# A change to a kernel

A Trainium2 kernel in raw Bass. Each change is traced through the code before it is run; then its result is given, and at the end why.

## The reference

~~~python
import numpy as np
import jax
import jax.numpy as jnp
def _softmax(x, axis=-1):
    return jax.nn.softmax(x, axis=axis)
def _gelu(x):
    return jax.nn.gelu(x, approximate=True)
def _silu(x):
    return jax.nn.silu(x)
def _sigmoid(x):
    return jax.nn.sigmoid(x)
def _layernorm(x, axis=-1, eps=1e-5):
    m = jnp.mean(x, axis=axis, keepdims=True)
    v = jnp.var(x, axis=axis, keepdims=True)
    return (x - m) / jnp.sqrt(v + eps)
def _scatter_add(tgt, idx, src, axis=0):
    return tgt.at[idx].add(src)
def _segment_sum(src, seg, n):
    return jax.ops.segment_sum(src, seg, n)
kernel_name = 'mk_adj_resnorm_d1_adj_512_8852c8'
def setup_inputs(seed: int = 0):
    np.random.seed(seed)
    _w = jnp.asarray
    def _rec_inputs():
        import jax
        import jax.numpy as jnp
        _gk = jax.random.key(seed)
        x = -0.000929 + 1 * jax.random.normal(jax.random.fold_in(_gk, 1), (8, 2048, 512), jnp.float32)
        _a = jax.random.bernoulli(jax.random.fold_in(_gk, 2), 0.0078125, (2048, 2048))
        adj = _a.astype(jnp.int32)
        return x, adj
    x, adj = _rec_inputs()
    def _L0_gnn_setup():
        import jax, jax.numpy as jnp
        import numpy as np
        B, K, DIN, DOUT = (32, 64, 512, 512)
        key = jax.random.key(seed)
        k1, k2, k3, k4 = jax.random.split(key, 4)
        x = jax.random.normal(k1, (B, K, DIN), dtype=jnp.float32)
        adj = jax.random.randint(k2, (K, K), 0, 2, dtype=jnp.int32)
        W = jax.random.normal(k3, (DOUT, 2 * DIN), dtype=jnp.float32) * 0.02
        b = jax.random.normal(k4, (DOUT,), dtype=jnp.float32) * 0.02
        return {'x': x, 'adj': adj, 'W': W, 'b': b}
    _L0_gnn_all = _L0_gnn_setup()
    _L0_gnn_in = {k: v for k, v in _L0_gnn_all.items() if k in ('W', 'b', )}
    del _L0_gnn_all
    return {
        "x": x,
        "adj": adj,
        "L0_gnn_W": _L0_gnn_in["W"],
        "L0_gnn_b": _L0_gnn_in["b"],
    }
def reference(x, adj, L0_gnn_W, L0_gnn_b):
    import jax
    import jax.numpy as jnp
    def _L0_gnn_ref(x, adj, W, b):
        import jax, jax.numpy as jnp
        import numpy as np
        B, K, DIN, DOUT = (32, 64, 512, 512)
        Din = x.shape[-1]
        Wi, Wj = (W[:, :Din], W[:, Din:])
        mi = jnp.einsum('bkd,od->bko', x, Wi)
        mj = jnp.einsum('bkd,od->bko', x, Wj)
        a = adj.astype(x.dtype)
        deg = a.sum(axis=1)
        out = deg[None, :, None] * (mi + b) + jnp.einsum('ij,bjo->bio', a, mj)
        return out
    x = _layernorm(x + _L0_gnn_ref(x, adj, L0_gnn_W, L0_gnn_b), axis=-1)
    return x
_drawn_inputs = setup_inputs
def setup_inputs(seed=0):
    import zlib
    import numpy as np
    out = dict(_drawn_inputs(seed))
    spreads = {}
    factors = {}
    for name, (base, spread) in spreads.items():
        noise = np.random.default_rng([zlib.crc32(name.encode()), seed]).standard_normal(out[name].shape)
        drawn = base * np.exp(spread * noise) if base else spread * noise
        out[name] = jnp.asarray(drawn.astype(out[name].dtype))
    for name, factor in factors.items():
        out[name] = (out[name] * factor).astype(out[name].dtype)
    return out
~~~

## The kernel

This version passes the check below.

~~~python
import concourse.bass as bass
from concourse import mybir
from contextlib import ExitStack
def bass_adj_resnorm(nc, x, adj, W, b, out):
    fp32 = mybir.dt.float32
    fp32r = mybir.dt.float32r
    bf16 = mybir.dt.bfloat16
    i32 = mybir.dt.int32
    u32 = mybir.dt.uint32
    i8 = mybir.dt.int8
    ALU = mybir.AluOpType
    ACT = mybir.ActivationFunctionType
    NB, N, D = x.shape
    DO = W.shape[0]
    P = 128
    NT = N // P
    DK = D // P
    OT = DO // P
    GT = 4
    NG = NT // GT
    NP = NT // 2
    HALF = NT // 2
    LN = 7
    EPS = 1e-5
    HI_BITS = 0xFFFFF000
    x_pairs = x.rearrange("b (q s p) d -> (b q) p s d", s=2, p=P)
    out_pairs = out.rearrange("b (q s p) d -> (b q) p s d", s=2, p=P)
    adj_tiles = adj.rearrange("(t p) n -> t p n", p=P)
    w_rows = W.rearrange("(t p) d -> p t d", p=P)
    ctx = ExitStack()
    with ctx:
        def sb(name, shape, dt):
            return ctx.enter_context(nc.sbuf_tensor(name, shape, dt))
        def pb(name):
            return ctx.enter_context(nc.psum_tensor(name, [P, 512], fp32))
        def sem(name):
            return ctx.enter_context(nc.semaphore(name))
        adjT8 = sb("adjT8", [P, NT, NT, P], i8)
        adjT = [sb(f"adjT{s}", [P, NT, P], fp32r) for s in range(2)]
        mj_hi = sb("mj_hi", [P, NT, DO], fp32r)
        mj_lo = sb("mj_lo", [P, NT, DO], fp32r)
        r = sb("r", [P, NT, DO], fp32)
        WT = sb("WT", [P, 2 * DK, DO], fp32)
        x_in = [sb(f"x_in{s}", [P, 2, D], fp32) for s in range(2)]
        xT = [sb(f"xT{s}", [P, DK, P], fp32) for s in range(2)]
        mj_top = [sb(f"mj_top{s}", [P, DO], fp32) for s in range(2)]
        stage = sb("stage", [P, OT, 2 * D], fp32)
        adj_in = [stage[:, 2 * s:2 * s + 2, :].rearrange("p t d -> p (t d)").bitcast(i32) for s in range(2)]
        adj_bf = [sb(f"adj_bf{s}", [P, N], bf16) for s in range(2)]
        bias = sb("bias", [P, DO], fp32)
        deg = sb("deg", [P, NT], fp32)
        ident = sb("ident", [P, P], fp32)
        ident_bf = sb("ident_bf", [P, P], bf16)
        stats = sb("stats", [P, 6], fp32)
        mean_var = sb("mean_var", [P, 2], fp32)
        var_eps = sb("var_eps", [P, 1], fp32)
        std = sb("std", [P, 1], fp32)
        inv0 = sb("inv0", [P, 1], fp32)
        newton = sb("newton", [P, 2], fp32)
        inv_std = sb("inv_std", [P, 1], fp32)
        xT_ps = [pb(f"xT_ps{s}") for s in range(2)]
        mj_ps = [pb(f"mj_ps{s}") for s in range(2)]
        mi_ps = [pb(f"mi_ps{s}") for s in range(2)]
        agg_ps = [pb(f"agg_ps{s}") for s in range(2)]
        adjT_ps = [a[:, :].bitcast(bf16) for a in agg_ps]
        wT_ps = [mi_ps[0], mi_ps[1], agg_ps[0], agg_ps[1]]
        x_loaded = [sem(f"x_loaded{s}") for s in range(2)]
        w_loaded = [sem("wi_loaded"), sem("wj_loaded")]
        b_loaded = sem("b_loaded")
        adj_loaded = [sem(f"adj_loaded{s}") for s in range(2)]
        out_stored = sem("out_stored")
        zeroed = sem("zeroed")
        ident_ready = sem("ident_ready")
        wT_in_psum = sem("wT_in_psum")
        wT_even = sem("wT_even")
        wT_odd = sem("wT_odd")
        xT_in_psum = sem("xT_in_psum")
        xT_ready = sem("xT_ready")
        mj_ready = sem("mj_ready")
        mi_ready = sem("mi_ready")
        top_ready = sem("top_ready")
        hi_ready = sem("hi_ready")
        lo_ready = sem("lo_ready")
        mib_ready = sem("mib_ready")
        r_ready = sem("r_ready")
        adj_cast = sem("adj_cast")
        adjT_in_psum = sem("adjT_in_psum")
        adjT8_ready = sem("adjT8_ready")
        adjT_ready = sem("adjT_ready")
        agg_ready = sem("agg_ready")
        sum_ready = sem("sum_ready")
        ln_step = sem("ln_step")
        std_ready = sem("std_ready")
        norm_ready = sem("norm_ready")
        block = ctx.enter_context(nc.Block())
        def over_batches(eng, batch):
            batch(0)
            with eng.Fori(1, NB - 1) as bt:
                batch(bt)
            batch(NB - 1)
        def over_groups(eng, bt, group, last_apart=True):
            first = 0
            if isinstance(bt, int) and bt == 0:
                group(0)
                first = 1
            end = NG - 1 if last_apart else NG
            with eng.Fori(first, end) as g:
                group(g)
            if last_apart:
                group(NG - 1)
        def known(*v):
            return all(isinstance(a, int) for a in v)
        @block.sync
        def _(sp):
            def load_pair(q, slot):
                sp.dma_start(x_in[slot][:, :, :], x_pairs[q]).then_inc(x_loaded[slot], 16)
            def load_next(q, slot):
                sp.wait_ge(r_ready, 2 * (q - 1))
                load_pair(q, slot)
            def load_adj(t, slot):
                sp.wait_ge(adj_cast, t - 1)
                sp.dma_start(adj_in[slot], adj_tiles[t]).then_inc(adj_loaded[slot], 16)
            load_pair(0, 0)
            sp.dma_start(stage[:, :, D:], w_rows[:, :, D:]).then_inc(w_loaded[1], 16)
            sp.dma_start(stage[:, :, :D], w_rows[:, :, :D]).then_inc(w_loaded[0], 16)
            sp.dma_start(bias[:, :], b.partition_broadcast(P)).then_inc(b_loaded, 16)
            load_pair(1, 1)
            sp.wait_ge(wT_in_psum, 2 * DK)
            for slot in range(2):
                sp.dma_start(adj_in[slot], adj_tiles[slot]).then_inc(adj_loaded[slot], 16)
            def batch(bt):
                if known(bt) and bt == 0:
                    load_adj(2, 0)
                    load_adj(3, 1)
                    with sp.Fori(1, NG) as g:
                        for s in range(2):
                            load_next(2 * g + s, s)
                            for u in range(2):
                                load_adj(4 * g + 2 * s + u, u)
                else:
                    with sp.Fori(1, NG) as g:
                        for s in range(2):
                            load_next(NP * bt + 2 * g + s, s)
                if not (known(bt) and bt == NB - 1):
                    for s in range(2):
                        load_next(NP * bt + NP + s, s)
                with sp.Fori(0, NP) as k:
                    sp.wait_ge(norm_ready, NT * bt + 2 * k + 2)
                    sp.dma_start(out_pairs[NP * bt + k], r[:, bass.ds(2 * k, 2), :]).then_inc(out_stored, 16)
            over_batches(sp, batch)
            sp.wait_ge(out_stored, 16 * NP * NB)
        @block.gpsimd
        def _(pool):
            for m in (ident, ident_bf):
                pool.memset(m[:, :], 0.0).then_inc(zeroed, 1)
            pool.wait_ge(zeroed, 2)
            for m in (ident, ident_bf):
                pool.affine_select(out=m[:, :], in_=m[:, :], compare_op=ALU.not_equal, fill=1.0, base=0,
                                   pattern=[[-1, P]], channel_multiplier=1).then_inc(ident_ready, 1)
        @block.tensor
        def _(pe):
            def transpose_x(n, u, slot_value):
                if u % 2 == 0:
                    pe.wait_ge(x_loaded[u // 2], slot_value)
                for k in range(DK):
                    last = nc.tensor.transpose(xT_ps[u % 2][:, k * P:(k + 1) * P],
                                               x_in[u // 2][:, u % 2, k * P:(k + 1) * P], ident[:, :])
                last.then_inc(xT_in_psum, 1)
            def transpose_w(half):
                pe.wait_ge(w_loaded[half], 16)
                for k in range(DK):
                    if half == 0:
                        pe.wait_ge(wT_odd if k % 2 else wT_even, k // 2 + 1)
                    for t in range(OT):
                        last = nc.tensor.transpose(wT_ps[k][:, t * P:(t + 1) * P],
                                                   stage[:, t, half * D + k * P:half * D + (k + 1) * P],
                                                   ident[:, :])
                    last.then_inc(wT_in_psum, 1)
            def transpose_adj(t):
                pe.wait_ge(adj_cast, t + 1)
                for h in range(2):
                    if not (known(t) and t == 0):
                        pe.wait_ge(adjT8_ready, 2 * t - 1 + h)
                    for c in range(HALF):
                        j = h * HALF + c
                        last = nc.tensor.transpose(adjT_ps[h][:, c * P:(c + 1) * P],
                                                   adj_bf[t_slot[0]][:, j * P:(j + 1) * P], ident_bf[:, :])
                    last.then_inc(adjT_in_psum, 1)
            t_slot = [0]
            def project(n, s, dst, half, free, ready, wait_free):
                if wait_free:
                    pe.wait_ge(free, n - 1)
                for k in range(DK):
                    last = nc.tensor.matmul(dst[s][:, :], xT[s][:, k, :], WT[:, half * DK + k, :],
                                            start=(k == 0), stop=(k == DK - 1))
                last.then_inc(ready, 1)
            def aggregate(bt, i, s, first, wait_free):
                m = NT * bt + i
                if wait_free:
                    pe.wait_ge(sum_ready, m - 1)
                pe.wait_ge(adjT_ready, m + 1)
                for j in range(NT):
                    if first and j >= NT - 2:
                        n = NT * bt + j
                        pe.wait_ge(hi_ready, n + 1)
                        pe.wait_ge(lo_ready, n + 1)
                    for part in (mj_hi, mj_lo):
                        last = nc.tensor.matmul(agg_ps[s][:, :], adjT[s][:, j, :], part[:, j, :],
                                                start=(j == 0 and part is mj_hi),
                                                stop=(j == NT - 1 and part is mj_lo))
                last.then_inc(agg_ready, 1)
            def batch(bt):
                zero = known(bt) and bt == 0
                def group(g):
                    start = zero and known(g) and g == 0
                    end = known(g) and g == NG - 1
                    for u in range(GT):
                        n = NT * bt + GT * g + u
                        if not (end and u == GT - 1):
                            v = (u + 1) % GT
                            pair = NG * bt + g + (1 if v == 0 else 0)
                            transpose_x(n + 1, v, 16 * (pair + 1))
                        pe.wait_ge(xT_ready, n + 1)
                        if start and u == 0:
                            pe.wait_ge(wT_even, DK // 2)
                            pe.wait_ge(wT_odd, DK // 2)
                        project(n, u % 2, mj_ps, 1, lo_ready, mj_ready, not (start and u < 2))
                        if start and u == 0:
                            transpose_w(0)
                            pe.wait_ge(wT_even, DK)
                            pe.wait_ge(wT_odd, DK)
                        project(n, u % 2, mi_ps, 0, r_ready, mi_ready, not (start and u < 2))
                        if zero and not (start and u == 0):
                            t_slot[0] = (u - 1) % 2
                            transpose_adj(GT * g + u - 1)
                over_groups(pe, bt, group)
                if zero:
                    t_slot[0] = (NT - 1) % 2
                    transpose_adj(NT - 1)
                    pe.wait_ge(adjT8_ready, 2 * NT)
                for i in range(2):
                    aggregate(bt, i, i, i == 0, not (zero))
                with pe.Fori(1, NP - 1) as k:
                    for i in range(2):
                        aggregate(bt, 2 * k + i, i, False, True)
                if not (known(bt) and bt == NB - 1):
                    transpose_x(NT * bt + NT, 0, 16 * (NG * bt + NG + 1))
                for i in range(2):
                    aggregate(bt, NT - 2 + i, i, False, True)
            pe.wait_ge(ident_ready, 2)
            transpose_x(0, 0, 16)
            transpose_w(1)
            over_batches(pe, batch)
        @block.scalar
        def _(act):
            def copy_wT(half, k):
                act.wait_ge(wT_in_psum, (1 - half) * DK + k + 1)
                nc.scalar.activation(WT[:, half * DK + k, :], wT_ps[k][:, :], ACT.Copy).then_inc(wT_even, 1)
            def copy_xT(n, s, wait_free):
                if wait_free:
                    act.wait_ge(mi_ready, n - 1)
                act.wait_ge(xT_in_psum, n + 1)
                nc.scalar.activation(xT[s][:, :, :].rearrange("p k i -> p (k i)"), xT_ps[s][:, :],
                                     ACT.Copy).then_inc(xT_ready, 1)
            def cast_adj(t, s, wait_free):
                if wait_free:
                    act.wait_ge(adjT_in_psum, 2 * t - 2)
                act.wait_ge(adj_loaded[s], 8 * (t - s) + 16)
                nc.scalar.activation(adj_bf[s][:, :], adj_in[s], ACT.Copy,
                                     accum_out=deg[:, bass.ds(t, 1)]).then_inc(adj_cast, 1)
            def copy_hi(n, t, s):
                act.wait_ge(top_ready, n + 1)
                nc.scalar.activation(mj_hi[:, bass.ds(t, 1), :].rearrange("p t d -> p (t d)"),
                                     mj_top[s][:, :], ACT.Copy).then_inc(hi_ready, 1)
            def widen_adjT(i, s):
                nc.scalar.activation(adjT[s][:, :, :].rearrange("p t i -> p (t i)"),
                                     adjT8[:, bass.ds(i, 1), :, :].rearrange("p a t i -> p (a t i)"),
                                     ACT.Copy).then_inc(adjT_ready, 1)
            def root(m):
                act.wait_ge(ln_step, LN * m + 3)
                nc.scalar.activation(std[:, :], var_eps[:, :], ACT.Sqrt).then_inc(std_ready, 1)
            def batch(bt):
                zero = known(bt) and bt == 0
                def group(g):
                    start = zero and known(g) and g == 0
                    end = known(g) and g == NG - 1
                    if end:
                        for i in range(2):
                            if zero:
                                act.wait_ge(adjT8_ready, 2 * i + 2)
                            widen_adjT(i, i)
                    for u in range(GT):
                        n = NT * bt + GT * g + u
                        if not (end and u == GT - 1):
                            copy_xT(n + 1, (u + 1) % 2, not (start and u == 0))
                        if zero:
                            cast_adj(GT * g + u, u % 2, not (start and u < 2))
                        copy_hi(n, GT * g + u, u % 2)
                over_groups(act, bt, group)
                with act.Fori(0, NP - 1) as k:
                    for i in range(2):
                        m = NT * bt + 2 * k + i
                        act.wait_ge(agg_ready, m + 1)
                        if zero:
                            act.wait_ge(adjT8_ready, 4 * k + 2 * i + 6)
                        widen_adjT(2 * k + i + 2, i)
                        root(m)
                if not (known(bt) and bt == NB - 1):
                    copy_xT(NT * bt + NT, 0, True)
                for i in range(2):
                    root(NT * bt + NT - 2 + i)
            act.wait_ge(xT_in_psum, 1)
            nc.scalar.activation(xT[0][:, :, :].rearrange("p k i -> p (k i)"), xT_ps[0][:, :],
                                 ACT.Copy).then_inc(xT_ready, 1)
            for half in (1, 0):
                for k in range(0, DK, 2):
                    copy_wT(half, k)
            over_batches(act, batch)
        @block.vector
        def _(dve):
            def copy_wT(half, k):
                dve.wait_ge(wT_in_psum, (1 - half) * DK + k + 1)
                nc.vector.tensor_copy(WT[:, half * DK + k, :], wT_ps[k][:, :]).then_inc(wT_odd, 1)
            def slot(buf, t):
                return buf[:, bass.ds(t, 1), :].rearrange("p t d -> p (t d)")
            def split_mj(n, t, s, wait_free):
                if wait_free:
                    dve.wait_ge(hi_ready, n - 1)
                dve.wait_ge(mj_ready, n + 1)
                nc.vector.tensor_scalar(mj_top[s][:, :].bitcast(u32), mj_ps[s][:, :].bitcast(u32),
                                        HI_BITS, None, ALU.bitwise_and).then_inc(top_ready, 1)
                dve.wait_ge(top_ready, n + 1)
                nc.vector.tensor_tensor(slot(mj_lo, t), mj_ps[s][:, :], mj_top[s][:, :],
                                        ALU.subtract).then_inc(lo_ready, 1)
            def residual(n, t, u):
                dve.wait_ge(mi_ready, n + 1)
                nc.vector.tensor_tensor(slot(r, t), mi_ps[u % 2][:, :], bias[:, :], ALU.add).then_inc(mib_ready, 1)
                dve.wait_ge(mib_ready, n + 1)
                nc.vector.scalar_tensor_tensor(slot(r, t), slot(r, t), deg[:, bass.ds(t, 1)],
                                               x_in[u // 2][:, u % 2, :], ALU.mult, ALU.add).then_inc(r_ready, 1)
            def copy_adjT(t):
                for h in range(2):
                    dve.wait_ge(adjT_in_psum, 2 * t + h + 1)
                    nc.vector.tensor_copy(
                        adjT8[:, bass.ds(t, 1), h * HALF:(h + 1) * HALF, :].rearrange("p a t i -> p (a t i)"),
                        adjT_ps[h]).then_inc(adjT8_ready, 1)
            def normalise(m, i, s):
                dve.wait_ge(agg_ready, m + 1)
                nc.vector.tensor_tensor(slot(r, i), agg_ps[s][:, :], slot(r, i), ALU.add).then_inc(sum_ready, 1)
                dve.drain()
                nc.vector.bn_stats(stats[:, :], slot(r, i)).then_inc(ln_step, 1)
                dve.drain()
                nc.vector.bn_aggr(mean_var[:, :], stats[:, :]).then_inc(ln_step, 1)
                dve.wait_ge(ln_step, LN * m + 2)
                nc.vector.tensor_scalar_add(var_eps[:, :], mean_var[:, 1:2], EPS).then_inc(ln_step, 1)
                dve.wait_ge(std_ready, m + 1)
                nc.vector.reciprocal(inv0[:, :], std[:, :]).then_inc(ln_step, 1)
                dve.wait_ge(ln_step, LN * m + 4)
                nc.vector.scalar_tensor_tensor(newton[:, 0:1], inv0[:, :], var_eps[:, :], inv0[:, :],
                                               ALU.mult, ALU.mult).then_inc(ln_step, 1)
                dve.wait_ge(ln_step, LN * m + 5)
                nc.vector.tensor_scalar(newton[:, 1:2], newton[:, 0:1], -0.5, 1.5,
                                        ALU.mult, ALU.add).then_inc(ln_step, 1)
                dve.wait_ge(ln_step, LN * m + 6)
                nc.vector.tensor_tensor(inv_std[:, :], inv0[:, :], newton[:, 1:2], ALU.mult).then_inc(ln_step, 1)
                dve.wait_ge(ln_step, LN * m + 7)
                nc.vector.tensor_scalar(slot(r, i), slot(r, i), mean_var[:, 0:1], inv_std[:, :],
                                        ALU.subtract, ALU.mult).then_inc(norm_ready, 1)
            def batch(bt):
                zero = known(bt) and bt == 0
                def group(g):
                    start = zero and known(g) and g == 0
                    for u in range(GT):
                        t = GT * g + u
                        n = NT * bt + t
                        split_mj(n, t, u % 2, not (start and u < 2))
                        if start and u == 0:
                            for k in range(1, DK, 2):
                                copy_wT(0, k)
                            dve.wait_ge(b_loaded, 16)
                        if zero:
                            dve.wait_ge(adj_cast, t + 1)
                        elif u == 0:
                            dve.wait_ge(out_stored, 16 * NP * bt)
                        residual(n, t, u)
                        if zero and not (start and u == 0):
                            copy_adjT(t - 1)
                over_groups(dve, bt, group, last_apart=False)
                if zero:
                    copy_adjT(NT - 1)
                with dve.Fori(0, NP) as k:
                    for i in range(2):
                        normalise(NT * bt + 2 * k + i, 2 * k + i, i)
            for k in range(1, DK, 2):
                copy_wT(1, k)
            over_batches(dve, batch)
def kernel(**inputs):
    import numpy as _np
    import concourse.bacc as _bacc
    from concourse import mybir as _mybir
    from concourse.bass_utils import run_bass_kernel_spmd as _run
    nc = _bacc.Bacc("TRN2", target_bir_lowering=False, num_devices=1)
    arrays, args = {}, []
    for name in ("x", "adj", "L0_gnn_W", "L0_gnn_b"):
        a = _np.ascontiguousarray(inputs[name])
        arrays[f"in_{name}"] = a
        args.append(nc.dram_tensor(f"in_{name}", a.shape, _mybir.dt.from_np(a.dtype), kind="ExternalInput").ap())
    shape = arrays["in_x"].shape
    args.append(nc.dram_tensor("out_0", shape, _mybir.dt.float32, kind="ExternalOutput").ap())
    bass_adj_resnorm(nc, *args)
    r = _run(nc, [arrays], core_ids=[0])
    return r.results[0]["out_0"]
~~~

## The check

Each version is built for the chip and then run in the instruction-level simulator with its race detector on. The run must end, and the outputs must be finite and agree with the reference within bounds. A version can fail by a data race, a semaphore race, a deadlock, NaN or inf, wrong values, a read of memory that it has not written, or a refusal by the build. The simulator fills memory that was never written with NaN and refuses most reads of bytes that still belong to an earlier tile.

## Change 1, to the kernel above

~~~diff
--- before.py
+++ after.py
@@ -16,6 +16,8 @@
     NT = N // P
     DK = D // P
     OT = DO // P
+    B = 32
+    Q = P // B
     GT = 4
     NG = NT // GT
     NP = NT // 2
@@ -42,7 +44,7 @@
         r = sb("r", [P, NT, DO], fp32)
         WT = sb("WT", [P, 2 * DK, DO], fp32)
         x_in = [sb(f"x_in{s}", [P, 2, D], fp32) for s in range(2)]
-        xT = [sb(f"xT{s}", [P, DK, P], fp32) for s in range(2)]
+        xT = [sb(f"xT{s}", [P, 2, DK, P], fp32) for s in range(2)]
         mj_top = [sb(f"mj_top{s}", [P, DO], fp32) for s in range(2)]
         stage = sb("stage", [P, OT, 2 * D], fp32)
         adj_in = [stage[:, 2 * s:2 * s + 2, :].rearrange("p t d -> p (t d)").bitcast(i32) for s in range(2)]
@@ -58,12 +60,12 @@
         inv0 = sb("inv0", [P, 1], fp32)
         newton = sb("newton", [P, 2], fp32)
         inv_std = sb("inv_std", [P, 1], fp32)
-        xT_ps = [pb(f"xT_ps{s}") for s in range(2)]
+        aux_ps = [pb(f"aux_ps{s}") for s in range(2)]
         mj_ps = [pb(f"mj_ps{s}") for s in range(2)]
         mi_ps = [pb(f"mi_ps{s}") for s in range(2)]
         agg_ps = [pb(f"agg_ps{s}") for s in range(2)]
-        adjT_ps = [a[:, :].bitcast(bf16) for a in agg_ps]
-        wT_ps = [mi_ps[0], mi_ps[1], agg_ps[0], agg_ps[1]]
+        wT_ps = [agg_ps[0], agg_ps[1], aux_ps[0], aux_ps[1]]
+        adjT_ps = [a[:, :].bitcast(bf16) for a in aux_ps]
         x_loaded = [sem(f"x_loaded{s}") for s in range(2)]
         w_loaded = [sem("wi_loaded"), sem("wj_loaded")]
         b_loaded = sem("b_loaded")
@@ -74,20 +76,19 @@
         wT_in_psum = sem("wT_in_psum")
         wT_even = sem("wT_even")
         wT_odd = sem("wT_odd")
-        xT_in_psum = sem("xT_in_psum")
         xT_ready = sem("xT_ready")
         mj_ready = sem("mj_ready")
         mi_ready = sem("mi_ready")
         top_ready = sem("top_ready")
         hi_ready = sem("hi_ready")
         lo_ready = sem("lo_ready")
-        mib_ready = sem("mib_ready")
         r_ready = sem("r_ready")
         adj_cast = sem("adj_cast")
         adjT_in_psum = sem("adjT_in_psum")
         adjT8_ready = sem("adjT8_ready")
         adjT_ready = sem("adjT_ready")
         agg_ready = sem("agg_ready")
+        degb_ready = sem("degb_ready")
         sum_ready = sem("sum_ready")
         ln_step = sem("ln_step")
         std_ready = sem("std_ready")
@@ -159,13 +160,6 @@
                                    pattern=[[-1, P]], channel_multiplier=1).then_inc(ident_ready, 1)
         @block.tensor
         def _(pe):
-            def transpose_x(n, u, slot_value):
-                if u % 2 == 0:
-                    pe.wait_ge(x_loaded[u // 2], slot_value)
-                for k in range(DK):
-                    last = nc.tensor.transpose(xT_ps[u % 2][:, k * P:(k + 1) * P],
-                                               x_in[u // 2][:, u % 2, k * P:(k + 1) * P], ident[:, :])
-                last.then_inc(xT_in_psum, 1)
             def transpose_w(half):
                 pe.wait_ge(w_loaded[half], 16)
                 for k in range(DK):
@@ -187,11 +181,11 @@
                                                    adj_bf[t_slot[0]][:, j * P:(j + 1) * P], ident_bf[:, :])
                     last.then_inc(adjT_in_psum, 1)
             t_slot = [0]
-            def project(n, s, dst, half, free, ready, wait_free):
+            def project(n, u, dst, half, free, ready, wait_free):
                 if wait_free:
                     pe.wait_ge(free, n - 1)
                 for k in range(DK):
-                    last = nc.tensor.matmul(dst[s][:, :], xT[s][:, k, :], WT[:, half * DK + k, :],
+                    last = nc.tensor.matmul(dst[u % 2][:, :], xT[u // 2][:, u % 2, k, :], WT[:, half * DK + k, :],
                                             start=(k == 0), stop=(k == DK - 1))
                 last.then_inc(ready, 1)
             def aggregate(bt, i, s, first, wait_free):
@@ -213,42 +207,32 @@
                 zero = known(bt) and bt == 0
                 def group(g):
                     start = zero and known(g) and g == 0
-                    end = known(g) and g == NG - 1
                     for u in range(GT):
                         n = NT * bt + GT * g + u
-                        if not (end and u == GT - 1):
-                            v = (u + 1) % GT
-                            pair = NG * bt + g + (1 if v == 0 else 0)
-                            transpose_x(n + 1, v, 16 * (pair + 1))
-                        pe.wait_ge(xT_ready, n + 1)
+                        if u % 2 == 0:
+                            pe.wait_ge(xT_ready, NP * bt + 2 * g + u // 2 + 1)
                         if start and u == 0:
                             pe.wait_ge(wT_even, DK // 2)
                             pe.wait_ge(wT_odd, DK // 2)
-                        project(n, u % 2, mj_ps, 1, lo_ready, mj_ready, not (start and u < 2))
+                        project(n, u, mj_ps, 1, lo_ready, mj_ready, not (start and u < 2))
                         if start and u == 0:
                             transpose_w(0)
                             pe.wait_ge(wT_even, DK)
                             pe.wait_ge(wT_odd, DK)
-                        project(n, u % 2, mi_ps, 0, r_ready, mi_ready, not (start and u < 2))
+                        project(n, u, mi_ps, 0, r_ready, mi_ready, not (start and u < 2))
                         if zero and not (start and u == 0):
                             t_slot[0] = (u - 1) % 2
                             transpose_adj(GT * g + u - 1)
-                over_groups(pe, bt, group)
+                over_groups(pe, bt, group, last_apart=False)
                 if zero:
                     t_slot[0] = (NT - 1) % 2
                     transpose_adj(NT - 1)
-                    pe.wait_ge(adjT8_ready, 2 * NT)
                 for i in range(2):
                     aggregate(bt, i, i, i == 0, not (zero))
-                with pe.Fori(1, NP - 1) as k:
+                with pe.Fori(1, NP) as k:
                     for i in range(2):
                         aggregate(bt, 2 * k + i, i, False, True)
-                if not (known(bt) and bt == NB - 1):
-                    transpose_x(NT * bt + NT, 0, 16 * (NG * bt + NG + 1))
-                for i in range(2):
-                    aggregate(bt, NT - 2 + i, i, False, True)
             pe.wait_ge(ident_ready, 2)
-            transpose_x(0, 0, 16)
             transpose_w(1)
             over_batches(pe, batch)
         @block.scalar
@@ -256,18 +240,18 @@
             def copy_wT(half, k):
                 act.wait_ge(wT_in_psum, (1 - half) * DK + k + 1)
                 nc.scalar.activation(WT[:, half * DK + k, :], wT_ps[k][:, :], ACT.Copy).then_inc(wT_even, 1)
-            def copy_xT(n, s, wait_free):
-                if wait_free:
-                    act.wait_ge(mi_ready, n - 1)
-                act.wait_ge(xT_in_psum, n + 1)
-                nc.scalar.activation(xT[s][:, :, :].rearrange("p k i -> p (k i)"), xT_ps[s][:, :],
-                                     ACT.Copy).then_inc(xT_ready, 1)
             def cast_adj(t, s, wait_free):
                 if wait_free:
                     act.wait_ge(adjT_in_psum, 2 * t - 2)
                 act.wait_ge(adj_loaded[s], 8 * (t - s) + 16)
                 nc.scalar.activation(adj_bf[s][:, :], adj_in[s], ACT.Copy,
                                      accum_out=deg[:, bass.ds(t, 1)]).then_inc(adj_cast, 1)
+            def copy_adjT(t):
+                for h in range(2):
+                    act.wait_ge(adjT_in_psum, 2 * t + h + 1)
+                    nc.scalar.activation(
+                        adjT8[:, bass.ds(t, 1), h * HALF:(h + 1) * HALF, :].rearrange("p a t i -> p (a t i)"),
+                        adjT_ps[h], ACT.Copy).then_inc(adjT8_ready, 1)
             def copy_hi(n, t, s):
                 act.wait_ge(top_ready, n + 1)
                 nc.scalar.activation(mj_hi[:, bass.ds(t, 1), :].rearrange("p t d -> p (t d)"),
@@ -286,32 +270,25 @@
                     end = known(g) and g == NG - 1
                     if end:
                         for i in range(2):
-                            if zero:
-                                act.wait_ge(adjT8_ready, 2 * i + 2)
                             widen_adjT(i, i)
                     for u in range(GT):
                         n = NT * bt + GT * g + u
-                        if not (end and u == GT - 1):
-                            copy_xT(n + 1, (u + 1) % 2, not (start and u == 0))
                         if zero:
                             cast_adj(GT * g + u, u % 2, not (start and u < 2))
+                            if not (start and u == 0):
+                                copy_adjT(GT * g + u - 1)
                         copy_hi(n, GT * g + u, u % 2)
                 over_groups(act, bt, group)
+                if zero:
+                    copy_adjT(NT - 1)
                 with act.Fori(0, NP - 1) as k:
                     for i in range(2):
                         m = NT * bt + 2 * k + i
                         act.wait_ge(agg_ready, m + 1)
-                        if zero:
-                            act.wait_ge(adjT8_ready, 4 * k + 2 * i + 6)
                         widen_adjT(2 * k + i + 2, i)
                         root(m)
-                if not (known(bt) and bt == NB - 1):
-                    copy_xT(NT * bt + NT, 0, True)
                 for i in range(2):
                     root(NT * bt + NT - 2 + i)
-            act.wait_ge(xT_in_psum, 1)
-            nc.scalar.activation(xT[0][:, :, :].rearrange("p k i -> p (k i)"), xT_ps[0][:, :],
-                                 ACT.Copy).then_inc(xT_ready, 1)
             for half in (1, 0):
                 for k in range(0, DK, 2):
                     copy_wT(half, k)
@@ -332,19 +309,24 @@
                 dve.wait_ge(top_ready, n + 1)
                 nc.vector.tensor_tensor(slot(mj_lo, t), mj_ps[s][:, :], mj_top[s][:, :],
                                         ALU.subtract).then_inc(lo_ready, 1)
+            def transpose_pair(q, slot, quadrants, slot_value):
+                if quadrants[0] == 0:
+                    dve.wait_ge(x_loaded[slot], slot_value)
+                for a in quadrants:
+                    blocks = x_in[slot][a * B:(a + 1) * B, :, :].rearrange("p s (k g c) -> p s k g c", g=Q, c=B)
+                    for g in range(Q):
+                        last = nc.vector.transpose(xT[slot][g * B:(g + 1) * B, :, :, a * B:(a + 1) * B],
+                                                   blocks[:, :, :, g, :])
+                if quadrants[-1] == Q - 1:
+                    last.then_inc(xT_ready, 1)
             def residual(n, t, u):
                 dve.wait_ge(mi_ready, n + 1)
-                nc.vector.tensor_tensor(slot(r, t), mi_ps[u % 2][:, :], bias[:, :], ALU.add).then_inc(mib_ready, 1)
-                dve.wait_ge(mib_ready, n + 1)
-                nc.vector.scalar_tensor_tensor(slot(r, t), slot(r, t), deg[:, bass.ds(t, 1)],
+                nc.vector.scalar_tensor_tensor(slot(r, t), mi_ps[u % 2][:, :], deg[:, bass.ds(t, 1)],
                                                x_in[u // 2][:, u % 2, :], ALU.mult, ALU.add).then_inc(r_ready, 1)
-            def copy_adjT(t):
-                for h in range(2):
-                    dve.wait_ge(adjT_in_psum, 2 * t + h + 1)
-                    nc.vector.tensor_copy(
-                        adjT8[:, bass.ds(t, 1), h * HALF:(h + 1) * HALF, :].rearrange("p a t i -> p (a t i)"),
-                        adjT_ps[h]).then_inc(adjT8_ready, 1)
             def normalise(m, i, s):
+                nc.vector.scalar_tensor_tensor(slot(r, i), bias[:, :], deg[:, bass.ds(i, 1)], slot(r, i),
+                                               ALU.mult, ALU.add).then_inc(degb_ready, 1)
+                dve.wait_ge(degb_ready, m + 1)
                 dve.wait_ge(agg_ready, m + 1)
                 nc.vector.tensor_tensor(slot(r, i), agg_ps[s][:, :], slot(r, i), ALU.add).then_inc(sum_ready, 1)
                 dve.drain()
@@ -370,27 +352,36 @@
                 zero = known(bt) and bt == 0
                 def group(g):
                     start = zero and known(g) and g == 0
+                    end = known(g) and g == NG - 1
                     for u in range(GT):
                         t = GT * g + u
                         n = NT * bt + t
+                        more = u % 2 == 0 and not (end and u == GT - 2)
+                        nxt = (NP * bt + 2 * g + u // 2 + 1, (u // 2 + 1) % 2)
+                        nxt_value = 16 * (NG * bt + g + 1 + u // 2)
                         split_mj(n, t, u % 2, not (start and u < 2))
+                        if more:
+                            transpose_pair(*nxt, range(Q // 2), nxt_value)
                         if start and u == 0:
                             for k in range(1, DK, 2):
                                 copy_wT(0, k)
-                            dve.wait_ge(b_loaded, 16)
                         if zero:
                             dve.wait_ge(adj_cast, t + 1)
                         elif u == 0:
                             dve.wait_ge(out_stored, 16 * NP * bt)
                         residual(n, t, u)
-                        if zero and not (start and u == 0):
-                            copy_adjT(t - 1)
-                over_groups(dve, bt, group, last_apart=False)
-                if zero:
-                    copy_adjT(NT - 1)
-                with dve.Fori(0, NP) as k:
+                        if more:
+                            transpose_pair(*nxt, range(Q // 2, Q), nxt_value)
+                over_groups(dve, bt, group)
+                with dve.Fori(0, NP - 1) as k:
                     for i in range(2):
                         normalise(NT * bt + 2 * k + i, 2 * k + i, i)
+                if not (known(bt) and bt == NB - 1):
+                    transpose_pair(NP * bt + NP, 0, range(Q), 16 * (NG * bt + NG + 1))
+                for i in range(2):
+                    normalise(NT * bt + NT - 2 + i, NT - 2 + i, i)
+            transpose_pair(0, 0, range(Q), 16)
+            dve.wait_ge(b_loaded, 16)
             for k in range(1, DK, 2):
                 copy_wT(1, k)
             over_batches(dve, batch)
~~~

### Trace

1. Hunks, in order.
   - Constants `B = 32`, `Q = 4`.
   - `xT` grows to `[P, 2, DK, P]`, holding one pair per slot.
   - `xT_ps` becomes `aux_ps`. `wT_ps` moves to agg0, agg1, aux0, aux1, and `adjT_ps` moves to aux.
   - Semaphores `xT_in_psum` and `mib_ready` go; `degb_ready` comes.
   - PE loses `transpose_x`, waits `xT_ready` once per pair, indexes `xT[u // 2][:, u % 2, k, :]`, and loses the `adjT8_ready` 2*NT wait.
   - ACT loses `copy_xT`, gains `copy_adjT`, and loses its `adjT8_ready` waits.
   - DVE gains `transpose_pair`, has a one-instruction `residual`, and adds bias*deg in `normalise`; the last group and last two normalises are peeled.

2. Space per partition. adjT8 32 KiB, adjT 16, mj_hi 32, mj_lo 32, r 32, WT 16, x_in 8, xT 8, mj_top 4, stage 16, adj_bf 8 and bias 2 make 206 KiB = 210944 bytes. deg 64, ident 512, ident_bf 256 and the small tiles 56 give 211832. The Trainium skill's SBUF page leaves about 208 KiB, so it fits with about 1,000 bytes over. PSUM is still eight banks.

3. Does the block transpose give the right layout? Input `[a*32.., s, k, g, c]` is x[token a*32+i, s, k*128+g*32+c]. The 32×32 transpose puts c on partition g*32+c and token a*32+i on the free axis, at `xT[slot][g*B.., s, k, a*B..]`. `project` wants partition = feature within k and free = token. The indices agree. The DVE transposes in 32×32 blocks, SBUF to SBUF, and there is a single tensor input, so the two-input quadrant hazard does not arise.

4. Are the load counts right? At u=0, g=1, bt=0 the pair is 3 in slot 1, its second load: `nxt_value` = 16*(0+1+1+0) = 32. At u=2, g=1 the pair is 4 in slot 0, its third load: 16*3 = 48. The tail of bt=0 takes pair 8 in slot 0: 16*(0+4+1) = 80, the fifth load. Does the load arrive? `load_next` for pair q waits `r_ready` 2(q-1). For pair 3 that is 4, and at n=4 the residuals 0 to 3 are already issued. Pair 8 needs 14, and 16 are done. No cycle.

5. Is `xT[slot]` overwritten early? At n=4 pair 3 overwrites pair 1 (tokens 2, 3). DVE has passed `residual(3)`, which waited `mi_ready` 4, and both projections of token 3 precede that on PE. Closed by `dve.wait_ge(mi_ready, n + 1)`. The reuse of `x_in` is closed by `r_ready`, incremented after the pair's transposes on a FIFO engine.

6. PSUM reuse. aux0 holds wT block 2 until PE has passed `pe.wait_ge(wT_even, DK)` and `wT_odd`; the first `transpose_adj` follows. Its `adjT8_ready` wait 2*t-1+h covers the previous copy of the same bank. agg0 and agg1 hold wT 0 and 1, drained by the same waits, so dropping the 2*NT wait is harmless to agg.

7. Does ACT read its own adjT8 safely? `copy_adjT(0)` increments `adjT8_ready`, PE waits on it in `transpose_adj(1)`, and ACT waits on the resulting `adjT_in_psum`. For t=15, `widen_adjT(2, 0)` follows the copy on FIFO ACT; its `adjT_ready` reaches PE's aggregate(2), and ACT waits `agg_ready` 3 long before widening 15. Closed.

8. `normalise` arithmetic: deg*mi + x, then + bias*deg, then + agg equals the reference sum. `degb_ready` is waited at m+1 before the dependent add. r slots 0 to 13 are covered through `r_ready` 14, PE's project(15) and `mi_ready`; slots 14 and 15 are covered by earlier `degb_ready` waits, whose increments follow the residuals. bias is covered by `b_loaded`.

9. Startup. DVE waits x_loaded[0], b_loaded, then wT. PE transposes W half 1 without needing ACT's old copy; project(0) needs xT_ready 1 and wT counts 2 and 2. ACT's half-0 copies wait wT_in_psum 5 and 7, which PE emits after project mj(0). No deadlock.

10. `xT_ready` used to come from ACT and now comes from DVE. What else did the old wait order? `aggregate` waits `hi_ready` only under `if first and j >= NT - 2`, that is for j = 14 and 15. Slots 0 to 13 of `mj_hi` must be covered earlier. Formerly PE waited `xT_ready` n+1 for n=15, incremented by ACT's `copy_xT(15)`, which stood in ACT's queue after `copy_hi(13)`. That gave PE hi 0 to 13.

11. What covers them now, at bt=1 (n = 16 + t)? PE's project for t=15 waits `lo_ready` 30, so split_mj of t=13 is done. That split waited `hi_ready` n-1 = 28, covering copy_hi of t = 0 to 11. Its `r_ready` wait 30 comes from residual(t=13), before split_mj(t=14), so it adds nothing. The last `xT_ready` of the group is incremented during g=3, u=0, on DVE, after residual(t=12), hence earlier still. `adjT_ready` 17 comes from `widen_adjT(0, 0)`, which ACT issues at the start of the end group, before copy_hi(t=12). `sum_ready` 15 belongs to the previous batch.

12. So `mj_hi[12]` and `mj_hi[13]`, written by ACT with counts `hi_ready` 29 and 30, are read by PE at j=12 and j=13 of aggregate(1, 0) before any wait that covers them; the next `hi_ready` wait, 31, stands at j=14. Could batch 0 hide it? There PE passes `transpose_adj(15)`, which waits `adj_cast` 16; cast_adj(15) follows copy_hi(14) on ACT, so batch 0 is covered. From bt=1, `if zero` removes that path and the pair stays unordered.

13. Does the timing matter? PE runs 24 matmuls on j=0 to 11 first, so the copies probably land and values may well be right. Yet no semaphore orders the ACT write before the PE read, and engines synchronise only through semaphores, as the Trainium skill's overview says. `mj_lo[12]` and `[13]` are covered by `lo_ready` 30; only `mj_hi` is exposed.

14. Weighing: layout, counts, banks, space and liveness close. The one fault is the unordered ACT write and PE read of `mj_hi` slots 12 and 13 from the second batch on, opened by removing `copy_xT` with its side ordering. Forecast: a data race reported on `mj_hi`. Some doubt remains over the build's acceptance of the new transpose operands.

Verdict before the run: it fails with a data race (chance of passing: 10 in 100).

### Result

The version failed with a data race.

~~~text
RaceCondition: Single-core race (core 0)
READ(mj_hi) without proper synchronization with prior op WRITE(mj_hi) which is Activation instruction #115, but this READ is only synchronized with Activation instructions through #113.
Prior Instruction I-1614 : ACT Activation wait:S[top_ready]>=R[Activation_tmp_1611] out=[dt.float32r@mj_hi_set+6144:[[8192, 128], [1, 512]]] in=[dt.float32@mj_top0_set:[[512, 128], [1, 512]], 0, 1, 0] func=ActivationFunctionType.Copy  update:S[hi_ready]++1
Current Instruction I-890 :  PE Matmult out=[dt.float32@agg_ps0_set:[[512, 128], [1, 512]]] in=[dt.float32r@mj_hi_set+6144:[[8192, 128], [1, 512]], dt.float32r@adjT0_set+1536:[[2048, 128], [1, 128]]] start_tensor_calc=False stop_tensor_calc=False tile_size=(128, 128) tile_position=(0, 0) 
~~~

## Trying a fix

Steps 10 to 12 found this fault: the read of mj_hi at offset 6144 is slot 12, written by Activation #115, while aggregate is covered only through #113. A repair must cover slots 12 and 13, so the existing hi_ready waits in aggregate start two slots earlier.

~~~diff
--- before.py
+++ after.py
@@ -195,5 +195,5 @@
                 pe.wait_ge(adjT_ready, m + 1)
                 for j in range(NT):
-                    if first and j >= NT - 2:
+                    if first and j >= NT - 4:
                         n = NT * bt + j
                         pe.wait_ge(hi_ready, n + 1)
~~~

In batch 1 the new waits ask for hi_ready 29 and 30 before slots 12 and 13 are read. Slots 0 to 11 remain covered by lo_ready 30, behind which stands the DVE wait for hi_ready 28. The copies do not depend on this aggregation, so no cycle arises, and the added counts grow with NT * bt. No space changes. The remaining risk is a second fault hidden behind the race, such as wrong values from the block transposes. Chance of passing: 91 in 100.

The patched version passed the check.

The run confirms that the wider condition in `aggregate` orders slots 12 and 13 and that no second fault hid behind the race; the patched version was not run on a chip. It cures the fault. The `lo_ready` waits that it adds at j = 12 and 13 ask for nothing new, since PE has already waited for 30 in `project`. The matmuls for j = 0 to 11 still come first, so no needed overlap is given up.

## Why change 1 failed

The deciding rule is the message's, and the Trainium skill's overview agrees: engines synchronise only through semaphores. Before the change, PE's `xT_ready` wait for `copy_xT(15)`, which stood after `copy_hi(13)` in ACT's queue, protected these reads. A chip could read the previous batch's `mj_hi` there; its timing was not run.

The trace in hindsight. Steps 10 to 12 decided it, and they hold: the side ordering lost with `copy_xT`, then the chain to `hi_ready` 28, then slots 12 and 13 from the second batch on. Slot 13 is not named by the message but follows from the same arithmetic. Step 14's doubt about the build accepting the transpose operands is settled: the program ran to the race. The patched version, which changes only one condition, also bears out in the simulator the layout, load counts and PSUM reuse of steps 3 to 9.

To carry over. When a copy is removed or moved from one engine to another, list every earlier access on the old engine that its semaphore also vouched for, and check that each later conflicting access is still ordered after it, by a wait of its own or through a chain of other waits, in later batches as well as the first.
